# A change to a kernel

A Trainium2 kernel in Tile for eight cores. Each change is traced through the code before it is run; then its result is given, and at the end why.

## The inputs

From the reference program:

~~~python
kernel_name = 'mk_decoder_postln_d1_seqx_r8_f8d048'
~~~

The reference program's inputs, by name, type and shape, before any split over the cores:

~~~text
x: bfloat16 [32, 56, 128]
ctx_1024: bfloat16 [32, 1500, 128]
L0_attn_Wq: bfloat16 [128, 128]
L0_attn_Wk: bfloat16 [128, 128]
L0_attn_Wv: bfloat16 [128, 128]
L0_attn_Wo: bfloat16 [128, 128]
L0_attn_Ww1: bfloat16 [128, 8]
L0_attn_Ww2: bfloat16 [8, 128]
L0_attn_Wb: bfloat16 [128, 16]
L0_attn_Wf: bfloat16 [128, 16]
L0_attn_delta: bfloat16 [16]
L0_xattn_Wq: bfloat16 [128, 128]
L0_xattn_bq: bfloat16 [128]
L0_xattn_Wk: bfloat16 [128, 128]
L0_xattn_bk: bfloat16 [128]
L0_xattn_Wv: bfloat16 [128, 128]
L0_xattn_bv: bfloat16 [128]
L0_ffn_ln1_g: bfloat16 [128]
L0_ffn_ln1_b: bfloat16 [128]
L0_ffn_w_qkv: bfloat16 [128, 384]
L0_ffn_b_qkv: bfloat16 [384]
L0_ffn_w_o: bfloat16 [128, 128]
L0_ffn_b_o: bfloat16 [128]
L0_ffn_ln2_g: bfloat16 [128]
L0_ffn_ln2_b: bfloat16 [128]
L0_ffn_gate_w: bfloat16 [128, 8]
L0_ffn_gate_b: bfloat16 [8]
L0_ffn_W1: bfloat16 [8, 128, 512]
L0_ffn_b1: bfloat16 [8, 512]
L0_ffn_W2: bfloat16 [8, 512, 128]
L0_ffn_b2: bfloat16 [8, 128]
~~~

## The kernel

This version passes the check below.

~~~python
import contextlib
import numpy as np
import ml_dtypes
from concourse import mybir
BF = mybir.dt.bfloat16
F32 = mybir.dt.float32
AF = mybir.ActivationFunctionType
ALU = mybir.AluOpType
AX = mybir.AxisListType
NB = 4
S = 56
D = 128
H = 16
HD = 8
NK = 1500
KC = 12
E = 8
DFF = 512
BIG = -30000.0
SCALE_HD = HD ** -0.5
EPS = 1e-5
def input_shard_spec():
    c8 = ("core_a", "core_b", "hbm")
    return {"x": (c8, None, None), "ctx_1024": (c8, None, None)}
def _consts():
    p = np.arange(128)
    c = np.arange(64)
    nat = 8 * (c % 8) + c // 8
    perm = np.zeros((128, 128))
    sel112 = np.zeros((128, 128))
    for e in range(2):
        for cc in range(64):
            if nat[cc] < S:
                perm[e * S + nat[cc], e * 64 + cc] = 1.0
        for s in range(S):
            sel112[e * S + s, e * 64 + s] = 1.0
    head = p // HD
    bd = (head[:, None] == head[None, :]).astype(float)
    hm = (head[:, None] == np.arange(H)[None, :]).astype(float)
    t = nat[p % 64]
    valid = nat < S
    first = {
        "perm": perm,
        "ident": np.eye(128),
        "bd": bd,
        "hm": hm,
        "vinit": (p[:, None] % HD == np.arange(HD)[None, :]).astype(float),
        "ntri": -(t[:, None] <= nat[None, :]).astype(float),
    }
    second = {
        "causal": np.where((nat[None, :] > t[:, None]) | ~valid[None, :], BIG, 0.0),
        "onesblk": ((p[:, None] // 64) == (p[None, :] // 64)).astype(float),
        "sel112": sel112,
        "hm48": np.repeat(hm, 48, axis=1),
    }
    for e in range(HD):
        second["sel%d" % e] = bd * (p[None, :] % HD == e)
    for a in range(7):
        second["diag%d" % a] = np.eye(128) * (p % 8 == a)[:, None]
    for pp in range(2):
        for r in range(2):
            m = np.zeros((128, 112))
            for e in range(2):
                for s in range(r, S, 2):
                    m[e * 64 + s, (2 * pp + e) * (S // 2) + s // 2] = 1.0
            second["pr%d%d" % (pp, r)] = m
    out = []
    for blocks in (first, second):
        offs, o = {}, 0
        for k, v in blocks.items():
            offs[k] = (o, v.shape[1])
            o += v.shape[1]
        table = np.concatenate(list(blocks.values()), axis=1).astype(np.float32).astype(ml_dtypes.bfloat16)
        out.append((table, offs))
    return out
def kernel(tc, ins, outs):
    nc = tc.nc
    out = outs[0]
    V, A, G, T = nc.vector, nc.scalar, nc.gpsimd, nc.tensor
    tabs = _consts()
    with contextlib.ExitStack() as st:
        sb = st.enter_context(tc.sbuf_pool(name="sb", bufs=1))
        ps = st.enter_context(tc.psum_pool(name="ps", bufs=7))
        pw_ = st.enter_context(tc.psum_pool(name="pw", bufs=1))
        def bank(shape, dt=F32, name="bk"):
            return ps.tile(shape, dt, name=name, tag="bank")
        def sbt(shape, dt, name):
            return sb.tile(shape, dt, name=name)
        A.preload_act_table_set("natural_log_exp_and_others")
        def load(shape, name, src, eng=nc.sync, dt=BF):
            t = sbt(shape, dt, name)
            eng.dma_start(out=t[:], in_=src)
            return t
        def row(key, n=None, lo=0):
            v = ins[key][:] if n is None else ins[key][lo:lo + n]
            return v.rearrange("(o h) -> o h", o=1)
        def col(key, lo=0, n=128):
            return ins[key][lo:lo + n].rearrange("(d o) -> d o", o=1)
        xn = load([112, 2, D], "xn",
                  ins["x"][:, :, :].rearrange("b s d -> (b s) d").rearrange("(p r) d -> r p d", p=2))
        cdr = [nc.inline_tensor(tabs[k][0], name="ctab%d" % k) for k in range(2)]
        ct = [None, None]
        ct[0] = load(list(tabs[0][0].shape), "cst0", cdr[0][:, :], nc.scalar)
        Ww1 = load([128, 8], "Ww1", ins["L0_attn_Ww1"][:, :])
        Ww2 = load([8, 128], "Ww2", ins["L0_attn_Ww2"][:, :])
        Wb = load([128, 16], "Wb", ins["L0_attn_Wb"][:, :])
        Wk = load([128, 128], "Wk", ins["L0_attn_Wk"][:, :])
        Wq = load([128, 128], "Wq", ins["L0_attn_Wq"][:, :])
        Wf = load([128, 16], "Wf", ins["L0_attn_Wf"][:, :])
        dl = load([1, 16], "dl", row("L0_attn_delta"))
        Wv = load([128, 128], "Wv", ins["L0_attn_Wv"][:, :])
        ct[1] = load(list(tabs[1][0].shape), "cst1", cdr[1][:, :])
        xWq = load([128, 128], "xWq", ins["L0_xattn_Wq"][:, :])
        xWk = load([128, 128], "xWk", ins["L0_xattn_Wk"][:, :])
        xWv = load([128, 128], "xWv", ins["L0_xattn_Wv"][:, :])
        xbq = load([128, 1], "xbq", col("L0_xattn_bq"))
        ctx = []
        for pp in range(2):
            t = load([125, 2, KC, D], "ctx%d" % pp, ins["ctx_1024"][2 * pp:2 * pp + 2].rearrange("b (p c) d -> p b c d", c=KC))
            ctx += [t[:, 0], t[:, 1]]
        Wo = load([128, 128], "Wo", ins["L0_attn_Wo"][:, :])
        bvb = load([128, D], "bvb", row("L0_xattn_bv").broadcast_to([128, D]))
        wqkv = load([128, 384], "wqkv", ins["L0_ffn_w_qkv"][:, :])
        bqkv = load([1, 128], "bqkv", row("L0_ffn_b_qkv", 128))
        bvc = load([128, 1], "bvc", col("L0_ffn_b_qkv", 256))
        w_o = load([128, 128], "w_o", ins["L0_ffn_w_o"][:, :])
        b_o = load([1, 128], "b_o", row("L0_ffn_b_o"))
        lnp = sbt([128, 4], BF, "lnp")
        for k, nm_ in enumerate(("ln1_g", "ln1_b", "ln2_g", "ln2_b")):
            nc.sync.dma_start(out=lnp[:, k:k + 1], in_=col("L0_ffn_" + nm_))
        gw = load([128, 8], "gw", ins["L0_ffn_gate_w"][:, :])
        gb = load([112, 8], "gb", row("L0_ffn_gate_b").broadcast_to([112, 8]))
        b1 = load([128, E, 4], "b1", ins["L0_ffn_b1"][:, :].rearrange("e (p c) -> p e c", c=4))
        b2 = load([8, 128], "b2", ins["L0_ffn_b2"][:, :])
        W1 = load([128, E, DFF], "W1", ins["L0_ffn_W1"][:, :, :].rearrange("e d f -> d e f"))
        W2 = load([128, E, 4, D], "W2", ins["L0_ffn_W2"][:, :, :].rearrange("e (p c) d -> p e c d", c=4))
        def C(k):
            for i in range(2):
                if k in tabs[i][1]:
                    o, n = tabs[i][1][k]
                    return ct[i][:, o:o + n]
        ident = C("ident")
        ones = sbt([1, 128], BF, "ones")
        V.memset(ones[:], 1.0)
        onesf = sbt([1, 128], F32, "onesf")
        V.memset(onesf[:], 1.0)
        eps5 = sbt([128, 1], F32, "eps5")
        V.memset(eps5[:], EPS)
        epsq = sbt([128, 1], F32, "epsq")
        V.memset(epsq[:], EPS * EPS)
        eps6 = sbt([128, 1], F32, "eps6")
        V.memset(eps6[:], 1e-6)
        with tc.manual_schedule(engines={mybir.EngineType.Pool, mybir.EngineType.DVE, mybir.EngineType.PE}):
            prall = [sbt([128, 16, 2, 8, 8], BF, "prall%d" % p) for p in range(2)]
            QS = [sbt([128, 6 * 128 + 8], BF, "QS%d" % p) for p in range(2)]
            QSv = [q[:, 0:768].rearrange("p (k b i a) -> p k b i a", k=6, b=2, i=8) for q in QS]
            Vbd = [sbt([128, 2, 8, 2, 9], BF, "Vbd%d" % p) for p in range(2)]
            P1 = [sbt([128, H, 64], BF, "P1%d" % p) for p in range(2)]
            for p in range(2):
                G.memset(prall[p][:, 9:16], 0.0)
            for p in range(2):
                V.memset(QS[p][:], 0.0)
            WbE = sbt([128, H, HD], BF, "WbE")
            G.tensor_copy(WbE[:], Wb[:].unsqueeze(2).broadcast_to([128, H, HD]))
            for p in range(2):
                G.memset(Vbd[p][:], 0.0)
                for u in range(2):
                    G.memset(Vbd[p][64 * u:64 * u + 64, :, :, u, 8:9], 1.0)
            Stf = [sbt([128, 2560], BF, "St%d" % p) for p in range(2)]
            Stv = [t[:, 0:9 * 256].rearrange("p (u s b a) -> p u s b a", u=9, s=16, b=2) for t in Stf]
            for p in range(2):
                V.tensor_copy(Stv[p][:, 0, 0:8].rearrange("p s b a -> p s (b a)"), C("vinit").unsqueeze(2).broadcast_to([128, 8, 16]))
            pxT = bank([128, 2, 128], F32, "pxT")
            xT = sbt([128, NB, 64], BF, "xT")
            for pp in range(2):
                T.matmul(pxT[:, pp, :], xn[:, pp, :], C("perm")[0:112], start=True, stop=True)
            V.tensor_copy(xT[:, 0:2].rearrange("p b c -> p (b c)"), pxT[:, 0])
            A.copy(xT[:, 2:4].rearrange("p b c -> p (b c)"), pxT[:, 1])
            pw1 = bank([8, 128], F32, "pw1")
            T.matmul(pw1[:], Ww1[:], C("ident"), start=True, stop=True)
            w1T = sbt([8, 128], BF, "w1T")
            A.copy(w1T[:], pw1[:])
            pw12 = bank([128, 128], F32, "pw12")
            T.matmul(pw12[:], w1T[:], Ww2[:], start=True, stop=True)
            W12 = sbt([128, 128], BF, "W12")
            V.tensor_copy(W12[:], pw12[:])
            lsb = sbt([128, 2, H], BF, "lsb")
            Rf = sbt([128, 2, H, 64], BF, "Rf")
            Lst = [[None, None], [None, None]]
            def logit_bank(pp, hh):
                L = bank([128, 8, 64], F32, "L")
                Lf = L[:].rearrange("p h j -> p (h j)")
                T.matmul(Lf, ident, C("causal").unsqueeze(1).broadcast_to([128, 8, 64]), start=True, stop=False, skip_group_check=True)
                T.matmul(Lf, C("onesblk"), Rf[:, pp, 8 * hh:8 * hh + 8, :].rearrange("p h j -> p (h j)"), start=False, stop=False, skip_group_check=True)
                Lst[pp][hh] = L
            def values(pp):
                pv = bank([128, 2, 128], F32, "pv")
                for e in range(2):
                    for u in range(2):
                        T.matmul(pv[64 * u:64 * u + 64, e, :], xT[:, 2 * pp + e, :], Wv[:], start=True, stop=True)
                for u in range(2):
                    A.copy(Vbd[pp][64 * u:64 * u + 64, :, :, u, 0:8],
                           pv[64 * u:64 * u + 64].rearrange("p b (k u d) -> p b k u d", u=2, d=8)[:, :, :, u, :])
            ctxT = [sbt([128, KC * 125], BF, "ctxT%d" % b) for b in range(NB)]
            Wqk = sbt([128, 128], BF, "Wqk")
            bqk = sbt([128, 1], F32, "bqk")
            WvT = sbt([128, 128], BF, "WvT")
            lng = sbt([128, 4], F32, "lng")
            b1f = sbt([128, E, 4], F32, "b1f")
            gwf = sbt([128, 8], F32, "gwf")
            gbf = sbt([112, 2, 8], F32, "gbf")
            identf = sbt([128, 128], F32, "identf")
            Wp = [sbt([128, 4, 4, 32], BF, "Wp%d" % k) for k in range(2)]
            brow = sbt([1, 4, 4, 32], BF, "brow")
            bor = sbt([1, 128], F32, "bor")
            borb = sbt([128, 128], F32, "borb")
            bq4 = sbt([128, 4], F32, "bq4")
            Vb3 = [sbt([128, 2, 4, 2, 2, 9], BF, "Vb3%d" % p) for p in range(2)]
            P3 = [sbt([128, H, 64], BF, "P3%d" % p) for p in range(2)]
            def ctx_unit(b, g0):
                p = bank([128, 4, 128], BF, "pc")
                for c in range(4):
                    T.transpose(p[:, c, 0:125], ctx[b][:, g0 + c, :], ident[0:125, 0:125])
                A.copy(ctxT[b][:, g0 * 125:(g0 + 4) * 125].rearrange("p (c k) -> p c k", k=125), p[:, :, 0:125])
            units = [(b, 4 * g) for b in range(NB) for g in range(3)]
            def background():
                values(0)
                values(1)
                yield
                pWqk = bank([128, 129], F32, "pWqk")
                T.matmul(pWqk[:, 0:128], xWq[:], xWk[:], start=True, stop=True)
                T.matmul(pWqk[:, 128:129], xWk[:], xbq[:], start=True, stop=True)
                A.copy(Wqk[:], pWqk[:, 0:128])
                A.mul(bqk[:], pWqk[:, 128:129], D ** -0.5)
                pWv = bank([128, 128], BF, "pWv")
                T.transpose(pWv[:], xWv[:], ident)
                A.copy(WvT[:], pWv[:])
                ctx_unit(*units.pop(0))
                yield
                for n in (3, 3, 3):
                    for _ in range(n):
                        ctx_unit(*units.pop(0))
                    yield
                for pp in range(2):
                    ctx_unit(*units.pop(0))
                    for hh in range(2):
                        logit_bank(pp, hh)
                    yield
            def late_prep():
                with tc.issue_after(pool_mark[-1].ins):
                    G.memset(brow[:], 0.0)
                    for k in range(2):
                        G.memset(Wp[k][:], 0.0)
                        src = wqkv[:, 128 * k:128 * k + 128].rearrange("p (g i d) -> p g i d", g=4, d=8)
                        if k == 0:
                            G.tensor_scalar(out=Wp[k][:, :, :, 0:8], in0=src, scalar1=SCALE_HD, scalar2=None, op0=ALU.mult)
                        else:
                            G.tensor_copy(Wp[k][:, :, :, 0:8], src)
                    G.tensor_scalar(out=brow[:, :, :, 0:8], in0=bqkv[:].rearrange("p (g i d) -> p g i d", g=4, d=8), scalar1=SCALE_HD, scalar2=None, op0=ALU.mult)
                    for p in range(2):
                        G.memset(Vb3[p][:], 0.0)
                        for u in range(2):
                            G.memset(Vb3[p][64 * u:64 * u + 64, :, :, :, u, 8:9], 1.0)
                        G.memset(P3[p][:], 0.0)
                    G.tensor_copy(lng[:], lnp[:])
                    G.tensor_copy(identf[:], ident)
                    G.tensor_copy(gwf[:], gw[:])
                    G.tensor_copy(gbf[:], gb[:].unsqueeze(1).broadcast_to([112, 2, 8]))
                    G.tensor_copy(b1f[:], b1[:])
                yield
            def bias_prep():
                pb = bank([128, 4], F32, "pb")
                for g in range(4):
                    T.matmul(pb[:, g:g + 1], brow[:, g].rearrange("p i d -> p (i d)"), ones[:, 0:1], start=True, stop=True)
                A.copy(bq4[:], pb[:])
                pbo = bank([1, 128], F32, "pbo")
                T.matmul(pbo[:], bvc[:], w_o[:], start=True, stop=False)
                T.matmul(pbo[:], ones[:, 0:1], b_o[:], start=False, stop=True)
                A.copy(bor[:], pbo[:])
                yield
                pbb = bank([128, 128], F32, "pbb")
                T.matmul(pbb[:], onesf[:], bor[:], start=True, stop=True)
                A.copy(borb[:], pbb[:])
                yield
            warm_state = [None]
            def warm(t, reps=4):
                if warm_state[0] is None:
                    warm_state[0] = pw_.tile([128, 512], F32, name="warm", tag="warm")
                T.matmul(warm_state[0][:, 0:128 * reps], C("bd"), t.unsqueeze(1).broadcast_to([128, reps, 128]), start=True, stop=True)
            def flip(PT, Pt, half):
                pT = bank([128, 4, 128], BF, "pT")
                for k in range(4):
                    h0 = 8 * half + 2 * k
                    T.transpose(pT[:, k, :], Pt[:, h0:h0 + 2, :].rearrange("p h j -> p (h j)"), ident)
                V.tensor_copy(PT[:, 4 * half:4 * half + 4], pT[:])
            def pv(pO, PT, Vb, half):
                for k in range(4 * half, 4 * half + 4):
                    for e in range(2):
                        T.matmul(pO[64 * e:64 * e + 64, k, :], PT[:, k, 64 * e:64 * e + 64],
                                 Vb[:, e, k].rearrange("p u d -> p (u d)"), start=True, stop=True)
            def ln_tiles(nm):
                return sbt([128, 6], F32, nm + "s"), sbt([128, 2], F32, nm + "m"), sbt([128, 2], F32, nm + "r")
            def rstd(o, mv, double=False):
                if double:
                    A.activation(o, mv[:, 1:2], AF.Ln, bias=epsq[:], scale=1.0 + EPS)
                else:
                    A.activation(o, mv[:, 1:2], AF.Ln, bias=eps5[:])
                A.activation(o, o, AF.Exp, scale=-0.5)
            def ln_apply(dst, r, m, rs, eng=None):
                (eng or V).tensor_scalar(out=dst, in0=r, scalar1=m, scalar2=rs, op0=ALU.subtract, op1=ALU.mult)
            x2 = sbt([128, 2, 128], F32, "x2")
            x3 = sbt([128, 2, 128], F32, "x3")
            xhi = sbt([128, 2, 128], BF, "xhi")
            xlo = sbt([128, 2, 128], BF, "xlo")
            h2T = sbt([128, 2, 112], BF, "h2T")
            h2Tf = sbt([128, 2, 112], F32, "h2Tf")
            last_pool, pool_mark, pvs = [None], [], []
            def stream(pp):
                n_ = lambda s: "%s_%d" % (s, pp)
                xTp = xT[:, 2 * pp:2 * pp + 2].rearrange("p b c -> p (b c)")
                fl = lambda t: t[:].rearrange("p b i a -> p (b i a)")
                wT = sbt([128, 2, 8, 8], BF, n_("wT"))
                bw = sbt([128, 2, 8, 8], BF, n_("bw"))
                qT = sbt([128, 2, 8, 8], BF, n_("qT"))
                sq = sbt([128, 128], BF, n_("sq"))
                zc = sbt([128, 128], F32, n_("zc"))
                ez = sbt([128, 128], F32, n_("ez"))
                li = sbt([128, 128], F32, n_("li"))
                pz = bank([128, 144], F32, "pz")
                T.matmul(pz[:, 0:128], WbE[:].rearrange("p h d -> p (h d)"), xTp, start=True, stop=True)
                pw = bank([128, 128], F32, "pw")
                T.matmul(pw[:], W12[:], xTp, start=True, stop=True)
                V.tensor_scalar(out=zc[:], in0=pz[:, 0:128], scalar1=-30.0, scalar2=None, op0=ALU.max)
                A.activation(sq[:], pw[:], AF.Square)
                V.tensor_copy(fl(wT), pw[:])
                yield
                pss = bank([128, 128], F32, "pss")
                T.matmul(pss[:], C("bd"), sq[:], start=True, stop=True)
                A.activation(ez[:], zc[:], AF.Exp, scale=-1.0)
                A.activation(ez[:], ez[:], AF.Ln, bias=1.0)
                A.activation(li[:], pss[:], AF.Ln, bias=eps6[:])
                pr = [sbt([128, 16, 2, 8], BF, n_("pr%d" % i)) for i in range(2)]
                tt = [sbt([128, 16, 2, 8], BF, n_("tt%d" % i)) for i in range(2)]
                def project(i):
                    n = 8 + i
                    wi = wT[:, :, i, :].unsqueeze(1).broadcast_to([128, n, 2, 8])
                    V.tensor_tensor(out=pr[i % 2][:, 0:n], in0=Stv[pp][:, i, 0:n], in1=wi, op=ALU.mult)
                    pd = bank([128, 16, 2, 8], F32, "pd")
                    T.matmul(pd[:, 0:n].rearrange("p s b a -> p (s b a)"), C("bd"), pr[i % 2][:, 0:n].rearrange("p s b a -> p (s b a)"), start=True, stop=True)
                    return pd
                pd = project(0)
                yield
                V.tensor_tensor(out=li[:], in0=li[:], in1=ez[:], op=ALU.add)
                A.activation(li[:], li[:], AF.Exp, scale=-1.0)
                pkq = bank([128, 2, 128], F32, "pkq")
                T.matmul(pkq[:, 0], Wk[:], xTp, start=True, stop=True)
                T.matmul(pkq[:, 1], Wq[:], xTp, start=True, stop=True)
                T.matmul(pz[:, 128:144], xTp, Wf[:], start=True, stop=False)
                T.matmul(pz[:, 128:144], ones[:], dl[:], start=False, stop=True)
                yield
                V.scalar_tensor_tensor(out=fl(bw), in0=pw[:], scalar=2.0, in1=li[:], op0=ALU.mult, op1=ALU.mult)
                A.copy(Stf[pp][:, 384:384 + 8 * 272].rearrange("p (j x) -> p j x", x=272)[:, :, 0:16].rearrange("p j (b a) -> p j b a", b=2),
                       pkq[:, 0].rearrange("p (b j a) -> p j b a", b=2, j=8))
                A.mul(fl(qT), pkq[:, 1], SCALE_HD)
                zf = pz[:, 128:144]
                az = sbt([128, 16], F32, n_("az"))
                A.activation(az[:], zf, AF.Abs)
                A.activation(az[:], az[:], AF.Exp, scale=-1.0)
                A.activation(az[:], az[:], AF.Ln, bias=1.0)
                yield
                for i in range(8):
                    n = 8 + i
                    cur, nxt = Stv[pp][:, i], Stv[pp][:, i + 1]
                    bi = bw[:, :, i, :].unsqueeze(1).broadcast_to([128, n, 2, 8])
                    qi = qT[:, :, i, :].unsqueeze(1).broadcast_to([128, n + 1, 2, 8])
                    V.tensor_tensor(out=tt[i % 2][:, 0:n], in0=pd[:, 0:n], in1=bi, op=ALU.mult)
                    yield
                    V.tensor_tensor(out=nxt[:, 0:n], in0=cur[:, 0:n], in1=tt[i % 2][:, 0:n], op=ALU.subtract)
                    yield
                    if i < 7:
                        pd = project(i + 1)
                    yield
                    if i == 0:
                        V.scalar_tensor_tensor(out=lsb[:, pp], in0=zf, scalar=0.0, in1=az[:], op0=ALU.min, op1=ALU.subtract)
                        G.tensor_tensor(out=Rf[:, pp], in0=lsb[:, pp, :].unsqueeze(2).broadcast_to([128, H, 64]),
                                        in1=C("ntri").unsqueeze(1).broadcast_to([128, H, 64]), op=ALU.mult)
                    last_pool[0] = (V if i >= 4 else G).tensor_tensor(out=prall[pp][:, 0:n + 1, :, i, :], in0=nxt[:, 0:n + 1], in1=qi, op=ALU.mult)
                    if i == 3:
                        pool_mark.append(last_pool[0])
                    if pp == 1:
                        next(bg, None)
                    yield
                fin = Stv[pp][:, 8]
                Ls = Lst[pp]
                Pe = sbt([128, 2, 8, 8], BF, n_("Pe"))
                A.copy(Pe[:], fin[:, 0:8].rearrange("p e b a -> p b a e"))
                yield
                pqt = bank([128, 2, 8, 8], F32, "pqt")
                for e in range(8):
                    T.matmul(pqt[:].rearrange("p b i a -> p (b i a)"), C("sel%d" % e), prall[pp][:, e].rearrange("p b i a -> p (b i a)"), start=(e == 0), stop=(e == 7))
                A.copy(QS[pp][:, 1:1 + 129 * 6].rearrange("p (k x) -> p k x", x=129)[:, :, 0:128].rearrange("p k (m a) -> p k m a", a=8)[:, :, :, 0],
                       pqt[:].rearrange("p b i a -> p a (b i)")[:, 1:7])
                PBD = sbt([128, 2, 5, H, 8], BF, n_("PBD"))
                for e in range(2):
                    V.tensor_tensor(out=PBD[:, e], in0=Pe[:, e, 1:6, :].unsqueeze(2).broadcast_to([128, 5, H, 8]),
                                    in1=C("bd").rearrange("p (h e) -> p h e", e=8).unsqueeze(1).broadcast_to([128, 5, H, 8]), op=ALU.mult)
                yield
                Kx = sbt([128, 2, H, 8, 6], BF, n_("Kx"))
                for e in range(2):
                    V.tensor_tensor(out=Kx[:, e], in0=fin[:, 8:16, e, 0:6].unsqueeze(1).broadcast_to([128, H, 8, 6]),
                                    in1=C("hm48").rearrange("p (h j a) -> p h j a", j=8, a=6), op=ALU.mult)
                def cross(kb):
                    for hh in range(2):
                        L4 = Ls[hh][:].rearrange("p h (j a) -> p h j a", a=8)
                        for e in range(2):
                            T.matmul(L4[64 * e:64 * e + 64, :, :, kb], QSv[pp][:, kb, e].rearrange("p i a -> p (i a)"), Kx[:, e, 8 * hh:8 * hh + 8, :, kb], start=False, stop=False, skip_group_check=True)
                def diag(a):
                    for hh in range(2):
                        L4 = Ls[hh][:].rearrange("p h (j a) -> p h j a", a=8)
                        T.matmul(L4[:, :, :, a], C("diag%d" % a), Sa[:, 8 * hh:8 * hh + 8, :], start=False, stop=False, skip_group_check=True)
                psa = bank([128, 8, H], F32, "psa")
                Sa = sbt([128, H, 8], BF, n_("Sa"))
                for kb in range(4, -1, -1):
                    na = 5 - kb
                    pR = bank([128, 2, 8, na], F32, "pR")
                    for e in range(2):
                        T.matmul(pR[:, e], PBD[:, e, kb].rearrange("p h e -> p (h e)"), QSv[pp][:, kb + 1, e, :, kb + 2:7], start=True, stop=True)
                    A.copy(QSv[pp][:, kb, :, :, kb + 2:7], pR[:])
                    if kb == 4:
                        for j in range(8):
                            T.matmul(psa[:, j, :], prall[pp][:, 8 + j].rearrange("p b i a -> p (b i a)"), C("hm"), start=True, stop=True)
                        A.copy(Sa[:], psa[:].rearrange("p j h -> p h j"))
                    elif kb == 3:
                        for a in range(3):
                            diag(a)
                    elif kb == 2:
                        diag(3)
                        diag(4)
                        cross(5)
                    elif kb == 1:
                        diag(5)
                        diag(6)
                        cross(4)
                    else:
                        cross(3)
                        cross(2)
                        cross(1)
                    yield
                cross(0)
                nm = sbt([128, 2, 8], BF, n_("nm"))
                for hh in range(2):
                    L = Ls[hh]
                    L7 = L[:].rearrange("p h (i a) -> p h i a", a=8)[:, :, :, 0:7]
                    V.tensor_reduce(out=nm[:, hh, :], in_=L7, axis=AX.XY, op=ALU.max, negate=True)
                yield
                if pp == 1:
                    yield
                for hh in range(2):
                    T.matmul(Ls[hh][:], ident, nm[:, hh, :].unsqueeze(2).broadcast_to([128, 8, 64]), start=False, stop=True, skip_group_check=True)
                    A.activation(P1[pp][:, 8 * hh:8 * hh + 8, :], Ls[hh][:], AF.Exp)
                yield
                PT = sbt([128, 8, 128], BF, n_("aPT"))
                flip(PT, P1[pp], 0)
                yield
                flip(PT, P1[pp], 1)
                if pp == 0:
                    yield
                yield
                pO = bank([128, 8, 18], F32, "pO")
                for half in range(2):
                    pv(pO, PT, Vbd[pp], half)
                rc = sbt([128, H], F32, n_("rc"))
                pO5 = pO[:].rearrange("p k (u d) -> p (k u) d", d=9)
                V.reciprocal(rc[:], pO5[:, :, 8])
                warm(PT[:, 7], 2)
                yield
                o1 = sbt([128, 128], BF, n_("o1"))
                V.tensor_tensor(out=o1[:].rearrange("p (h d) -> p h d", d=8), in0=pO5[:, :, 0:8],
                                in1=rc[:].unsqueeze(2).broadcast_to([128, 16, 8]), op=ALU.mult)
                yield
                py = bank([128, 128], F32, "py")
                T.matmul(py[:], C("sel112")[0:112], xn[:, pp, :], start=True, stop=False, skip_group_check=True)
                pt = bank([128, 128], BF, "pt")
                T.transpose(pt[:], o1[:], ident)
                oT = sbt([128, 2, 8, 8], BF, n_("oT"))
                A.copy(oT[:], pt[:].rearrange("p (e i a) -> p e a i", e=2, i=8))
                warm(o1[:], 2)
                yield
                for e in range(2):
                    T.matmul(py[64 * e:64 * e + 64, :], oT[:, e].rearrange("p a i -> p (a i)"), Wo[:], start=False, stop=True, skip_group_check=True)
                warm(oT[:].rearrange("p e a i -> p (e a i)"), 2)
                s6, mv, rs = ln_tiles(n_("l1"))
                V.bn_stats(out=s6[:], in_=py[:])
                yield
                V.bn_aggr(out=mv[:], in_=s6[:])
                rstd(rs[:, 0:1], mv)
                yield
                x1b = sbt([128, 128], BF, n_("x1b"))
                ln_apply(x1b[:], py[:], mv[:, 0:1], rs[:, 0:1])
                x1v = sbt([128, 128], F32, n_("x1v"))
                mr = sbt([128, 1], F32, n_("mr"))
                V.tensor_scalar(out=mr[:], in0=mv[:, 0:1], scalar1=rs[:, 0:1], scalar2=-1.0, op0=ALU.mult, op1=ALU.mult)
                A.activation(x1v[:], py[:], AF.Identity, scale=rs[:, 0:1], bias=mr[:])
                G.tensor_tensor(out=x1v[:], in0=x1v[:], in1=bvb[:], op=ALU.add)
                yield
                pt = bank([128, 128], BF, "pt")
                T.transpose(pt[:], x1b[:], ident)
                warm(x1b[:], 2)
                x1T = sbt([128, 128], BF, n_("x1T"))
                V.tensor_copy(x1T[:], pt[:])
                yield
                pqk = bank([128, 128], F32, "pqk")
                T.matmul(pqk[:], Wqk[:], x1T[:], start=True, stop=True)
                warm(x1T[:], 2)
                qk = sbt([128, 128], BF, n_("qk"))
                V.tensor_scalar(out=qk[:], in0=pqk[:], scalar1=D ** -0.5, scalar2=bqk[:], op0=ALU.mult, op1=ALU.add)
                yield
                m3 = sbt([128, 4], F32, n_("m3"))
                s3 = sbt([128, 4], F32, n_("s3"))
                P2 = sbt([128, NK], BF, n_("P2"))
                banks = []
                for c in range(3):
                    L = bank([128, 512], F32, "L2")
                    for e in range(2):
                        T.matmul(L[64 * e:64 * e + 64, 0:500], qk[:, e * 64:e * 64 + 64], ctxT[2 * pp + e][:, c * 500:c * 500 + 500], start=True, stop=True)
                    V.tensor_reduce(out=m3[:, c:c + 1], in_=L[:, 0:500], axis=AX.X, op=ALU.max, negate=False)
                    banks.append(L)
                V.tensor_reduce(out=m3[:, 3:4], in_=m3[:, 0:3], axis=AX.X, op=ALU.max, negate=True)
                yield
                PT2 = sbt([125, KC, 128], BF, n_("PT2"))
                for c in range(3):
                    if c == 1 and pp == 1:
                        yield
                    A.activation(P2[:, c * 500:c * 500 + 500], banks[c][:, 0:500], AF.Exp, bias=m3[:, 3:4], accum_out=s3[:, c:c + 1])
                    p = bank([125, 4, 128], BF, "pp2")
                    for u in range(4):
                        k = 4 * c + u
                        T.transpose(p[:, u, :], P2[:, k * 125:(k + 1) * 125], ident)
                    V.tensor_copy(PT2[:, 4 * c:4 * c + 4, :], p[:])
                rs2 = sbt([128, 1], F32, n_("rs2"))
                V.tensor_reduce(out=s3[:, 3:4], in_=s3[:, 0:3], axis=AX.X, op=ALU.add)
                V.reciprocal(rs2[:], s3[:, 3:4])
                if pp == 0:
                    yield
                pA = bank([128, 128], F32, "pA")
                for c in range(KC):
                    for e in range(2):
                        T.matmul(pA[:, 64 * e:64 * e + 64], ctx[2 * pp + e][:, c, :], PT2[:, c, 64 * e:64 * e + 64], start=(c == 0 and e == 0), stop=(c == KC - 1), skip_group_check=True)
                AT = sbt([128, 128], BF, n_("AT"))
                V.tensor_copy(AT[:], pA[:])
                yield
                po2 = bank([128, 128], F32, "po2")
                T.matmul(po2[:], AT[:], WvT[:], start=True, stop=True)
                warm(AT[:], 2)
                r2 = sbt([128, 128], F32, n_("r2"))
                V.scalar_tensor_tensor(out=r2[:], in0=po2[:], scalar=rs2[:], in1=x1v[:], op0=ALU.mult, op1=ALU.add)
                yield
                s6, mv, rs = ln_tiles(n_("l2"))
                V.bn_stats(out=s6[:], in_=r2[:])
                yield
                V.bn_aggr(out=mv[:], in_=s6[:])
                rstd(rs[:, 1:2], mv, double=True)
                yield
                hb = sbt([128, 128], BF, n_("hb"))
                ln_apply(hb[:], r2[:], mv[:, 0:1], rs[:, 1:2])
                rstd(rs[:, 0:1], mv)
                yield
                pt = bank([128, 128], BF, "pt")
                T.transpose(pt[:], hb[:], ident)
                warm(hb[:], 2)
                hT = sbt([128, 128], BF, n_("hT"))
                V.tensor_scalar(out=hT[:], in0=pt[:], scalar1=lng[:, 0:1], scalar2=lng[:, 1:2], op0=ALU.mult, op1=ALU.add)
                yield
                q4 = sbt([128, 4, 128], BF, n_("q4"))
                k4 = sbt([128, 4, 128], BF, n_("k4"))
                pa = bank([128, 4, 128], F32, "pa")
                pc = bank([128, 4, 128], F32, "pc4")
                for g in range(4):
                    T.matmul(pa[:, g, :], Wp[0][:, g].rearrange("p i d -> p (i d)"), hT[:], start=True, stop=True)
                V.tensor_tensor(out=q4[:], in0=pa[:], in1=bq4[:].unsqueeze(2).broadcast_to([128, 4, 128]), op=ALU.add)
                for g in range(4):
                    T.matmul(pc[:, g, :], Wp[1][:, g].rearrange("p i d -> p (i d)"), hT[:], start=True, stop=True)
                A.copy(k4[:], pc[:])
                yield
                if pp == 0:
                    pvs.append(bank([128, 2, 2, 128], F32, "pv"))
                pv3 = pvs[0][:, pp]
                for e in range(2):
                    for u in range(2):
                        T.matmul(pv3[64 * u:64 * u + 64, e, :], hT[:, e * 64:e * 64 + 64], wqkv[:, 256:384], start=True, stop=True)
                for e in range(2):
                    for u in range(2):
                        A.copy(Vb3[pp][64 * u:64 * u + 64, e, :, :, u, 0:8],
                               pv3[64 * u:64 * u + 64, e].rearrange("p (k u i d) -> p u i k d", u=2, i=4, d=8)[:, u])
                yield
                nm3 = sbt([128, 4, 4], BF, n_("nm3"))
                P3v = P3[pp][:].rearrange("p (i g) j -> p i g j", i=4)
                Lb = [bank([128, 4, 64], F32, "L3") for i in range(3 + (pp == 0))]
                if pp == 1:
                    Lb.append(pw_.tile([128, 4, 64], F32, name="L3w", tag="warm"))
                for g in range(4):
                    for i in range(4):
                        r0 = 32 * i
                        for e in range(2):
                            T.matmul(Lb[i][64 * e:64 * e + 64, g, :], q4[r0:r0 + 32, g, e * 64:e * 64 + 64], k4[r0:r0 + 32, g, e * 64:e * 64 + 64],
                                     start=(g == 0), stop=False, skip_group_check=True, tile_position=(r0, 64 * e))
                for i in range(4):
                    V.tensor_reduce(out=nm3[:, i], in_=Lb[i][:, :, 0:S], axis=AX.X, op=ALU.max, negate=True)
                def expo(i):
                    T.matmul(Lb[i][:], ident, nm3[:, i].unsqueeze(2).broadcast_to([128, 4, 64]), start=False, stop=True, skip_group_check=True)
                    A.activation(P3v[:, i, :, 0:S], Lb[i][:, :, 0:S], AF.Exp)
                yield
                for i in range(4):
                    if i == 2 and pp == 1:
                        yield
                    expo(i)
                if pp == 1:
                    warm_state[0] = None
                ln_apply(x2[:, pp], r2[:], mv[:, 0:1], rs[:, 0:1])
                x2b = sbt([128, 128], F32, n_("x2b"))
                G.tensor_tensor(out=x2b[:], in0=x2[:, pp], in1=borb[:], op=ALU.add)
                yield
                PT = sbt([128, 8, 128], BF, n_("bPT"))
                flip(PT, P3[pp], 0)
                yield
                flip(PT, P3[pp], 1)
                yield
                pO = bank([128, 8, 18], F32, "pO")
                for half in range(2):
                    pv(pO, PT, Vb3[pp][:].rearrange("p b i k u d -> p b (i k) u d"), half)
                warm(PT[:, 7], 2)
                pO6 = pO[:].rearrange("p k (u d) -> p (k u) d", d=9)
                rc3 = sbt([128, H], F32, n_("rc3"))
                V.reciprocal(rc3[:], pO6[:, :, 8])
                yield
                o3 = sbt([128, 128], BF, n_("o3"))
                V.tensor_tensor(out=o3[:].rearrange("p (g i d) -> p i g d", g=4, d=8), in0=pO6[:, :, 0:8].rearrange("p (i g) d -> p i g d", i=4),
                                in1=rc3[:].rearrange("p (i g) -> p i g", i=4).unsqueeze(3).broadcast_to([128, 4, 4, 8]), op=ALU.mult)
                yield
                pt = bank([128, 128], BF, "pt")
                T.transpose(pt[:], o3[:], ident)
                warm(o3[:], 2)
                o3T = sbt([128, 128], BF, n_("o3T"))
                V.tensor_copy(o3T[:], pt[:])
                yield
                py3 = bank([128, 128], F32, "py3")
                T.matmul(py3[:], o3T[:], w_o[:], start=True, stop=True)
                warm(o3T[:], 2)
                V.tensor_tensor(out=x3[:, pp], in0=py3[:], in1=x2b[:], op=ALU.add)
                yield
                s6, mv, rs = ln_tiles(n_("l4"))
                V.bn_stats(out=s6[:], in_=x3[:, pp])
                yield
                V.bn_aggr(out=mv[:], in_=s6[:])
                rstd(rs[:, 0:1], mv)
                for _ in range(4):
                    warm(o3T[:])
                yield
                h2 = sbt([128, 128], F32, n_("h2"))
                ln_apply(h2[:], x3[:, pp], mv[:, 0:1], rs[:, 0:1])
                yield
                ptf = bank([128, 2, 64], F32, "ptf")
                T.transpose(ptf[:].rearrange("p e s -> p (e s)"), h2[:], identf[:])
                warm(o3T[:])
                if pp == 1:
                    warm(o3T[:], 2)
                A.activation(h2T[:, pp].rearrange("p (e s) -> p e s", e=2), ptf[:, :, 0:S], AF.Identity, scale=lng[:, 2:3], bias=lng[:, 3:4])
                V.tensor_scalar(out=h2Tf[:, pp].rearrange("p (e s) -> p e s", e=2), in0=ptf[:, :, 0:S], scalar1=lng[:, 2:3], scalar2=lng[:, 3:4], op0=ALU.mult, op1=ALU.add)
                x23 = sbt([128, 128], F32, n_("x23"))
                G.tensor_tensor(out=x23[:], in0=x2[:, pp], in1=x3[:, pp], op=ALU.add)
                G.tensor_copy(xhi[:, pp], x23[:])
                G.tensor_tensor(out=xlo[:, pp], in0=x23[:], in1=xhi[:, pp], op=ALU.subtract)
                yield
            bg = background()
            live = [stream(0), stream(1)]
            def advance(rounds):
                for _ in range(rounds):
                    for s in list(live):
                        if next(s, True):
                            live.remove(s)
            advance(36)
        for _ in late_prep():
            pass
        with tc.manual_schedule(engines={mybir.EngineType.PE, mybir.EngineType.DVE, mybir.EngineType.Activation}):
            advance(8)
            bp = bias_prep()
            while live:
                advance(1)
                next(bp, None)
        h2Tv = h2T[:].rearrange("p a c -> p (a c)")
        h2Tr = h2Tf[:].rearrange("p a (c r) -> p r (a c)", r=2)
        W1v = W1[:].rearrange("p e (f c) -> p e c f", c=4)
        hids = [[sbt([128, 224], BF, "hid%d%d" % (e, c)) for c in range(4)] for e in range(E)]
        m8 = sbt([112, 2, 8], F32, "m8")
        lg = sbt([112, 2, 8], F32, "lg")
        dg = sbt([112, 2, 8], F32, "dg")
        kg = sbt([112, 2, 8], F32, "kg")
        sg = sbt([112, 2], F32, "sg")
        ew = sbt([112, 2, 8], F32, "ew")
        ewT = sbt([8, 2, 112], BF, "ewT")
        acc = sbt([112, 2, 128], F32, "acc")
        def first_layer(e, n_dve):
            for c2 in range(2):
                ph = bank([128, 2, 224], F32, "ph")
                for u in range(2):
                    T.matmul(ph[:, u, :], W1v[:, e, 2 * c2 + u, :], h2Tv, start=True, stop=True)
                for u in range(2):
                    c = 2 * c2 + u
                    if c < 4 - n_dve:
                        A.activation(hids[e][c][:], ph[:, u, :], AF.Relu, bias=b1f[:, e, c:c + 1])
                    else:
                        V.tensor_scalar(out=hids[e][c][:], in0=ph[:, u, :], scalar1=b1f[:, e, c:c + 1], scalar2=0.0, op0=ALU.add, op1=ALU.max)
        def second_layer(e):
            po = (pw_ if e in (1, 5) else ps).tile([112, 2, 128], F32, name="po", tag="warm" if e in (1, 5) else "bank")
            for c in range(4):
                for r in range(2):
                    T.matmul(po[:, r, :], hids[e][c][:].rearrange("f (p r) -> f r p", r=2)[:, r], W2[:, e, c, :], start=(c == 0 and r == 0), stop=(c == 3), skip_group_check=True)
            for r in range(2):
                if e == 0:
                    V.tensor_scalar(out=acc[:, r, :], in0=po[:, r, :], scalar1=ew[:, r, 0:1], scalar2=None, op0=ALU.mult)
                else:
                    V.scalar_tensor_tensor(out=acc[:, r, :], in0=po[:, r, :], scalar=ew[:, r, e:e + 1], in1=acc[:, r, :], op0=ALU.mult, op1=ALU.add)
        with tc.manual_schedule(engines={mybir.EngineType.PE, mybir.EngineType.DVE, mybir.EngineType.Activation}):
            first_layer(0, 2)
            pg = pw_.tile([112, 2, 8], F32, name="pg", tag="warm")
            for r in range(2):
                T.matmul(pg[:, r, :], h2Tr[:, r], gwf[:], start=True, stop=True)
            V.tensor_tensor(out=lg[:], in0=pg[:], in1=gbf[:], op=ALU.add)
            for r in range(2):
                V.max(out=m8[:, r, :], in_=lg[:, r, :])
            V.tensor_tensor(out=dg[:], in0=lg[:], in1=m8[:, :, 0:1].broadcast_to([112, 2, 8]), op=ALU.subtract)
            V.tensor_tensor(out=kg[:], in0=lg[:], in1=m8[:, :, 1:2].broadcast_to([112, 2, 8]), op=ALU.is_ge)
            first_layer(1, 0)
            pb2 = bank([112, 2, 128], F32, "pb2")
            for r in range(2):
                for pp in range(2):
                    for k, xx in enumerate((xhi, xlo)):
                        T.matmul(pb2[:, r, :], C("pr%d%d" % (pp, r)), xx[:, pp], start=(pp == 0 and k == 0 and r == 0), stop=False, skip_group_check=True)
            A.activation(dg[:], dg[:], AF.Exp)
            V.tensor_tensor(out=dg[:], in0=dg[:], in1=kg[:], op=ALU.mult)
            V.tensor_reduce(out=sg[:], in_=dg[:], axis=AX.X, op=ALU.add)
            V.reciprocal(sg[:], sg[:])
            V.tensor_tensor(out=ew[:], in0=dg[:], in1=sg[:].unsqueeze(2).broadcast_to([112, 2, 8]), op=ALU.mult)
            first_layer(2, 2)
            first_layer(3, 0)
            pe_ = bank([8, 2, 112], F32, "pe")
            second_layer(0)
            for r in range(2):
                T.transpose(pe_[:, r, :], ew[:, r, :], identf[0:112, 0:112])
            V.tensor_copy(ewT[:], pe_[:])
            first_layer(4, 2)
            second_layer(1)
            first_layer(5, 0)
            for r in range(2):
                T.matmul(pb2[:, r, :], ewT[:, r], b2[:], start=False, stop=True, skip_group_check=True)
            second_layer(2)
            V.tensor_tensor(out=acc[:], in0=pb2[:], in1=acc[:], op=ALU.add)
            first_layer(6, 0)
            first_layer(7, 0)
            second_layer(3)
            second_layer(4)
            for e in range(5, E):
                second_layer(e)
            yb = sbt([112, 2, 128], BF, "yb")
            s6 = sbt([112, 2, 6], F32, "s6")
            mv = sbt([112, 2, 2], F32, "mv")
            rsf = sbt([112, 2], F32, "rsf")
            for r in range(2):
                V.bn_stats(out=s6[:, r], in_=acc[:, r])
            for r in range(2):
                V.bn_aggr(out=mv[:, r], in_=s6[:, r])
            A.activation(rsf[:], mv[:, :, 1], AF.Ln, bias=eps5[0:112])
            A.activation(rsf[:], rsf[:], AF.Exp, scale=-0.5)
            for r in range(2):
                ln_apply(yb[:, r, :], acc[:, r], mv[:, r, 0:1], rsf[:, r:r + 1])
        every = sbt([112, 8, 256], BF, "every")
        with tc.collective(replica_groups=[list(range(8))], shared_outs=[every[:]], sems=1) as cc:
            (recv,) = cc.sems
            cc.remote_dma_broadcast_einops(every[:], yb[:].rearrange("p a d -> p (a d)"), remote_sem=recv, repeat="R p f -> S p R f")
            cc.wait_inc(recv, 16, acquire=[every[:]])
        ov = out[:, :, :].rearrange("b s d -> (b s) d").rearrange("(c p r) d -> p c (r d)", c=8, r=2)
        nc.sync.dma_start(out=ov, in_=every[:])
~~~

## The check

Each version is built for the chip and then run in the instruction-level simulator with its race detector on. The run must end, and the outputs must be finite and agree with the reference within bounds. A version can fail by a data race, a semaphore race, a deadlock, NaN or inf, wrong values, a read of memory that it has not written, or a refusal by the build. The simulator fills memory that was never written with NaN and refuses most reads of bytes that still belong to an earlier tile. Tile gives a tile its slot at its first write; tiles of one tag take their slots in the order in which the code first writes them, while other ready work may be reordered; a deadlock over slots is found when the kernel is built. The race detector takes semaphore waits and drains, with what follows from them, as order. Queue order serves between TensorE's matmuls and transposes, except in the row-tile case below; on another engine it does not order a compute instruction's write after an earlier compute instruction's read, whatever the distance. It also counts as data races, when nothing orders them, two engines on one PSUM bank and 32-partition quadrant, reads included; two matmuls from different row tiles of one tiling mode into one bank and quadrant; and two Pool instructions in which different Q7 cores both read or both write the same 16 partitions, the cores being counted from each operand's start partition. A wait on an engine's compute instruction covers its earlier compute instructions. Most reads of SBUF or PSUM bytes last written under another tensor's name are refused, padding included.

## Change 1, to the kernel above

~~~diff
--- before.py
+++ after.py
@@ -314,7 +314,7 @@
             xlo = sbt([128, 2, 128], BF, "xlo")
             h2T = sbt([128, 2, 112], BF, "h2T")
             h2Tf = sbt([128, 2, 112], F32, "h2Tf")
-            last_pool, pool_mark, pvs = [None], [], []
+            last_pool, pool_mark, pvs, hTs = [None], [], [], []
             def stream(pp):
                 n_ = lambda s: "%s_%d" % (s, pp)
                 xTp = xT[:, 2 * pp:2 * pp + 2].rearrange("p b c -> p (b c)")
@@ -581,41 +581,53 @@
                 for g in range(4):
                     T.matmul(pc[:, g, :], Wp[1][:, g].rearrange("p i d -> p (i d)"), hT[:], start=True, stop=True)
                 A.copy(k4[:], pc[:])
+                def vcopy():
+                    pv3 = pvs[0][:, pp]
+                    for e in range(2):
+                        for u in range(2):
+                            A.copy(Vb3[pp][64 * u:64 * u + 64, e, :, :, u, 0:8],
+                                   pv3[64 * u:64 * u + 64, e].rearrange("p (k u i d) -> p u i k d", u=2, i=4, d=8)[:, u])
+                hTs.append(hT)
+                if pp == 1:
+                    pvs.append(bank([128, 2, 2, 128], F32, "pv"))
+                    for p in range(2):
+                        for e in range(2):
+                            for u in range(2):
+                                T.matmul(pvs[0][64 * u:64 * u + 64, p, e, :], hTs[p][:, e * 64:e * 64 + 64], wqkv[:, 256:384], start=True, stop=True)
                 yield
                 if pp == 0:
-                    pvs.append(bank([128, 2, 2, 128], F32, "pv"))
-                pv3 = pvs[0][:, pp]
-                for e in range(2):
-                    for u in range(2):
-                        T.matmul(pv3[64 * u:64 * u + 64, e, :], hT[:, e * 64:e * 64 + 64], wqkv[:, 256:384], start=True, stop=True)
-                for e in range(2):
-                    for u in range(2):
-                        A.copy(Vb3[pp][64 * u:64 * u + 64, e, :, :, u, 0:8],
-                               pv3[64 * u:64 * u + 64, e].rearrange("p (k u i d) -> p u i k d", u=2, i=4, d=8)[:, u])
-                yield
+                    vcopy()
                 nm3 = sbt([128, 4, 4], BF, n_("nm3"))
                 P3v = P3[pp][:].rearrange("p (i g) j -> p i g j", i=4)
-                Lb = [bank([128, 4, 64], F32, "L3") for i in range(3 + (pp == 0))]
+                Lb = []
+                def logits(ii):
+                    for i in ii:
+                        Lb.append(bank([128, 4, 64], F32, "L3"))
+                    for g in range(4):
+                        for i in ii:
+                            r0 = 32 * i
+                            for e in range(2):
+                                T.matmul(Lb[i][64 * e:64 * e + 64, g, :], q4[r0:r0 + 32, g, e * 64:e * 64 + 64], k4[r0:r0 + 32, g, e * 64:e * 64 + 64],
+                                         start=(g == 0), stop=False, skip_group_check=True, tile_position=(r0, 64 * e))
+                    for i in ii:
+                        V.tensor_reduce(out=nm3[:, i], in_=Lb[i][:, :, 0:S], axis=AX.X, op=ALU.max, negate=True)
+                logits(range(3 + (pp == 0)))
+                warm(hT[:])
                 if pp == 1:
-                    Lb.append(pw_.tile([128, 4, 64], F32, name="L3w", tag="warm"))
-                for g in range(4):
-                    for i in range(4):
-                        r0 = 32 * i
-                        for e in range(2):
-                            T.matmul(Lb[i][64 * e:64 * e + 64, g, :], q4[r0:r0 + 32, g, e * 64:e * 64 + 64], k4[r0:r0 + 32, g, e * 64:e * 64 + 64],
-                                     start=(g == 0), stop=False, skip_group_check=True, tile_position=(r0, 64 * e))
-                for i in range(4):
-                    V.tensor_reduce(out=nm3[:, i], in_=Lb[i][:, :, 0:S], axis=AX.X, op=ALU.max, negate=True)
+                    warm(hT[:])
                 def expo(i):
                     T.matmul(Lb[i][:], ident, nm3[:, i].unsqueeze(2).broadcast_to([128, 4, 64]), start=False, stop=True, skip_group_check=True)
                     A.activation(P3v[:, i, :, 0:S], Lb[i][:, :, 0:S], AF.Exp)
                 yield
+                if pp == 1:
+                    logits([3])
                 for i in range(4):
                     if i == 2 and pp == 1:
+                        vcopy()
                         yield
                     expo(i)
-                if pp == 1:
-                    warm_state[0] = None
+                    if i < 3:
+                        warm(hT[:], 2)
                 ln_apply(x2[:, pp], r2[:], mv[:, 0:1], rs[:, 0:1])
                 x2b = sbt([128, 128], F32, n_("x2b"))
                 G.tensor_tensor(out=x2b[:], in0=x2[:, pp], in1=borb[:], op=ALU.add)
@@ -624,6 +636,8 @@
                 flip(PT, P3[pp], 0)
                 yield
                 flip(PT, P3[pp], 1)
+                if pp == 0:
+                    yield
                 yield
                 pO = bank([128, 8, 18], F32, "pO")
                 for half in range(2):
@@ -681,7 +695,7 @@
             advance(36)
         for _ in late_prep():
             pass
-        with tc.manual_schedule(engines={mybir.EngineType.PE, mybir.EngineType.DVE, mybir.EngineType.Activation}):
+        if True:
             advance(8)
             bp = bias_prep()
             while live:
~~~

### Trace

1. The diff, hunk by hunk.
 - `hTs` joins the list initialisation: a Python list only.
 - The value matmuls move from each stream's own round into stream 1's projection round: one PSUM tile `pv` [128,2,2,128] F32, tag "bank". The evacuation becomes `vcopy()`. One `yield` goes.
 - `Lb` is filled by `logits(ii)`. Stream 0 takes four "bank" tiles; stream 1 takes three, then a fourth later, instead of `L3w` of tag "warm".
 - `warm(hT[:])` calls are added, and `warm_state[0] = None` goes.
 - Stream 0 gets one extra `yield` after its second `flip`.
 - `with tc.manual_schedule(...)` over PE, DVE and Activation becomes `if True:`.

2. Stream alignment. Do both streams reach the projections in one round, stream 0 first? Up to there stream 1 has an extra yield after `nm` and one at `c == 1`; stream 0 has one after `flip` and one before `pA`. The counts are equal, 2 and 2. Stream 0 appends its `hT` first, then stream 1 appends its own, so `hTs[0]` and `hTs[1]` are the right tiles. `pvs[0]` exists at the end of that round, and stream 0 calls `vcopy()` in the next one. No index error, no read before a write.

3. The `pv` bank. The tile holds 2*2*128*4 = 2048 bytes per partition, one bank. Eight matmuls each use `start=True`. The first, p=0 e=0 u=0, writes partitions 0-63; the last, p=1 e=1 u=1, writes partitions 64-127, columns 384-511. A start clears written-bits of the bank's quadrants, not data, as the Trainium skill's PSUM page states, and no result is accumulated later, so all eight survive. Both `vcopy` calls read with the same access pattern as before. ACT reads and PE writes share a tile, so Tile orders them. The memsets of `Vb3` precede in `late_prep`, so the strided writes land after them by dependency.

4. Closures and shapes. `nm3` and `Lb` are bound before `logits` is called. `logits(range(4))` for stream 0 appends indices 0..3. Stream 1 appends 0..2, then `logits([3])` makes index 3, before `expo(3)`. `nm3[:, 3]` is reduced in that call, before its matmul. `hT[:]` is [128,128] BF, broadcast to at most 512 moving columns; its output fits the [128,512] F32 warm bank. All are legal.

5. Slots of tag "bank". With seven slots, the live tiles in code order from the projection round are: `pv` (1), stream 0's L3 (4), stream 1's first three (3), total 8. In the earlier code both `vcopy`s finished before the L3 tiles, and the total was 7. Does the eighth first write wait for ever? The tile is `Lb[2]` of stream 1. It needs a release of one of: `pv`, held until stream 1's `vcopy`; four L3 of stream 0, each held until its `expo`; two L3 of stream 1. The `expo(0)` of stream 0 stands after the blocked matmul in code order. With PE held to code order, PE would stand at the blocked matmul and the release would never come.

6. Here the last hunk decides. `if True:` leaves PE, DVE and Activation free, so ready work may pass the blocked matmul. What does stream 0's `expo(0)` need? `nm3[:, 0]` comes from DVE reducing `Lb[0]`, whose slot is held; `ident` and `P3` are ready early. None of these needs tile 8 or a later one of the tag. So the identity matmul and the Exp run, L3[0] of stream 0 is released, and tile 8 can take its slot. Tile 9, stream 1's `Lb[3]`, can take a later release, such as that from `expo(1)` of stream 0. Tile 10 is `pT` of stream 0's `flip`, and it needs another: `expo(2)` and `expo(3)` release two more. Stream 1's `vcopy` needs only the `pv` matmuls and the `Vb3` memsets, and with stream 0's `vcopy` it releases `pv`. There is no cycle.

7. The rest of that region is also freed. Entering it, four logit banks are held and three remain. `pR` and `psa` are first written in the order pR0, psa0, pR1, psa1; each is evacuated by `A.copy` without needing a later tile. In the cross-attention, six L2 tiles plus `pp2` make 7; the second `pp2` waits on the first L2, whose Exp does not need it. `pa`, `pc` of both streams and `pv` make 5. The `bias_prep` banks are released by their own copies.

8. Accumulation under reordering. Could a `g=1` matmul without start run before `g=0` with start, so that a later clear makes the identity matmul overwrite? In one bank all four g need the same `q4` instruction, the same `A.copy` into `k4`, and the same slot, so they become ready together in code order; and same-bank TensorE pairs keep queue order. For blocked `Lb[2]` the first writer in code is g=0. `pA` starts only at c=0, e=0; e=1 writes the same bank later in code and follows it. `py`, `pqt` and the `Ls` accumulations overlap in bytes, so dependencies hold them.

9. Row tiles. `Lb[i]` receives only row tile 32*i, then the K=128 identity matmul, a different mode. When stream 1's `Lb[2]` reuses stream 0's `Lb[0]` bank, row tile 64 follows row tile 0. The reuse waits on ACT's Exp, which waited on the identity matmul, and a wait covers earlier TensorE instructions. Ordered.

10. Tag "warm". Without `L3w` and the reset, one warm tile lives to the last `warm(o3T[:])`. `pg` is the next tile of that tag and is written by PE later in code; nothing that warm needs depends on `pg`. Warm matmuls are full-height, so queue order serves. Nobody reads the warm data.

11. Yields at the end: stream 1's extra yield at i == 2 matches stream 0's new one after `flip`. `x2`, `x3`, `h2T` and `h2Tf` slices are per stream, and the mixture reads `h2T` and `h2Tf` after both finish. The semaphores of the collective are untouched.

12. Weighing. Race, unwritten read and wrong values each close above. The riskiest new access is stream 1's third L3 write, the eighth live bank on seven slots; the `if True:` line closes it, since stream 0's `expo(0)` may go ahead. The residue is a slot deadlock if the scheduler does not pass the blocked matmul. The forecast is a pass.

Verdict before the run: it passes the check (chance of passing: 71 in 100).

### Result

The version passed the check.

## Why change 1 passed

A near version deadlocked:

~~~text
concourse.bass_interp.DeadlockException: Deadlock detected!
Tile L3_1155 (needed by I-1160, InstMatmult from kernel.py::610) is waiting for a slot of tag 'bank' of pool 'ps' (bufs=7); all of that tag's slots are held by L3_1111, L3_1112, L3_1113, L3_1114, L3_1153, L3_1154, pv_1097.
If the tiles on a line above must be live at the same time, raise bufs= for their tag or give some of them another tag.
Core 0, ins I-1161, InstMatmult from kernel.py::610 deadlocked waiting for instruction I-1160, InstMatmult from kernel.py::610 to start in instruction I-1161
[cut]
~~~

From that version to this one:

~~~diff
--- before.py
+++ after.py
@@ -696,5 +696,5 @@
         for _ in late_prep():
             pass
-        with tc.manual_schedule(engines={mybir.EngineType.PE, mybir.EngineType.DVE, mybir.EngineType.Activation}):
+        if True:
             advance(8)
             bp = bias_prep()
~~~

Seven "bank" slots meet eight live tiles here: `pv`, four `L3` of stream 0 and three `L3` of stream 1. `pv` now stays live until stream 1's `vcopy()`, which is written only inside its expo loop, at `i == 2`. Stream 0's `L3` tiles are freed by `expo`, written after stream 1's `logits(range(3 + (pp == 0)))`.

The near version keeps PE, DVE and Activation in written order. Its message shows that state: `L3_1155` waits while `L3_1111` to `L3_1114`, `L3_1153`, `L3_1154` and `pv_1097` hold all seven slots. By the written order, `L3_1155` is stream 1's third logit tile, after `L3_1153` and `L3_1154`. The matmul of stream 0's `expo(0)`, which would lead to a release, stands behind the blocked one on PE, so the wait never ends.

The only differing line is `if True:`. Without the manual schedule, ready work may be reordered. Stream 0's identity matmul needs only `nm3[:, 0]`, `ident` and a bank it already holds, so it can pass the blocked matmul; the Exp then reads the bank and releases it. The deciding rule, that tiles of one tag get slots in written order while other ready work may move, is the check's. The near deadlock is found at build and gives no program.

On a chip. No chip run of this version is shown, and a pass in the simulator leaves that open.

The trace in hindsight. The forecast was right, by the right cause: steps 5 and 6 decided it. The result settles step 12's residue, whether the scheduler passes the blocked matmul.

Step 7's order "pR0, psa0, pR1, psa1" holds for the round of `kb == 4`: `psa = bank(...)` is called first but first written after that round's `pR`. The step leaves out the four `pR` that each stream writes afterwards. Its "Entering it, four logit banks are held" holds too: the region starts after `advance(36)`, and by then `background()` has written all four. Counting stream 0: 4 yields before the step loop, 8 times 4 in it, makes 36, so the `pR` rounds lie inside the freed region, as the step has it.

Step 8's claim that the four g become ready together rests on a guess about the scheduler.

To carry over. When a change lengthens a PSUM tile's life, count the tag's live tiles against `bufs` in first-write order. If the count exceeds it, check whether the releasing instruction is written after the blocked one on an engine held to written order.
